# A change to a kernel

A Trainium2 kernel in raw Bass. Each change is traced through the code before it is run; then its result is given, and at the end why.

## The inputs

From the reference program:

~~~python
kernel_name = 'mk_prb_d1_jaxref_r8_8d8976'
~~~

The reference program's inputs, by name, type and shape:

~~~text
L0_attn_x: float32 [16, 256, 128]
L0_attn_Wq: float32 [1024, 128]
L0_attn_Wk: float32 [1024, 128]
L0_attn_Wv: float32 [1024, 128]
L0_attn_Wa: float32 [1024, 128]
L0_attn_ba: float32 [1024]
L0_attn_Wb: float32 [16, 128]
L0_attn_bb: float32 [16]
L0_attn_Wg: float32 [16, 128]
L0_attn_bg: float32 [16]
L0_attn_WaR: float32 [1024, 128]
L0_attn_baR: float32 [1024]
L0_attn_Wo: float32 [128, 1024]
L0_attn_ln_w: float32 [128]
L0_attn_ln_b: float32 [128]
L0_ffn_w1_w: float32 [512, 128]
L0_ffn_w1_s: float32 [512]
L0_ffn_w2_w: float32 [512, 128]
L0_ffn_w2_s: float32 [512]
L0_ffn_h1_w: float32 [512, 512]
L0_ffn_h1_s: float32 [512]
L0_ffn_h2_w: float32 [512, 512]
L0_ffn_h2_s: float32 [512]
L0_ffn_w3_w: float32 [128, 512]
L0_ffn_w3_s: float32 [128]
~~~

## The kernel

This version passes the check below. Parts that the changes do not touch are left out, as marked.

~~~python
import math
from contextlib import ExitStack
import numpy as np
import concourse.bass as bass
from concourse import mybir
F32 = mybir.dt.float32
I32 = mybir.dt.int32
ALU = mybir.AluOpType
ACT = mybir.ActivationFunctionType
AX = mybir.AxisListType
P = 128
B, T, DM = 16, 256, 128
H, DH = 16, 64
DI = H * DH
HID = 512
NBLK = B * T // P
QD = H // 4
NQ = B * QD
LAST = NQ - 1
C = 64
NCH = T // C
SUB = 32
MID = SUB // 2 - 1
BASE = 16
# ... lines 25 to 33 stand in the diff
OPS = 6
LANE_W = BASE * SUB
LANE_RUN = LANE_W - BASE
WCOLS = 5 * 256
KF_S, QF_S, KP_S, KF_R, QF_R = range(5)
M_ID, M_BD, M_TRI, M_Z0, M_Z1 = 0, 128, 256, 448, 480
NCONST = 512
LATE_COLS = 2 * 10 * (T - C) + 2 * T + 2 * 4 * (T - C) + 2 * NM * C + NM * SUB + 14 * P + 2 * T
SEMAPHORES = {
    "ld_const": "constants loaded", "ld_x0": "x of the first group loaded", "ld_x": "x of the other groups loaded",
    "ld_up": "weights and scales of FFN's first layer loaded", "ld_h1": "those of the second", "ld_h2": "those of the third", "ld_w3": "those of the last",
    "ld_small": "norm's affine, beta's, gamma's and the decays' biases, beta's and gamma's weights loaded",
    "dve_link": "VectorE's last step of the norms", "consts_set": "VectorE's small constants", "root_set": "ScalarE's first root",
    "stat_ready": "variances (first group, other groups, second norm)", "rstd_sq": "deviations", "xn_ready": "normed rows",
    "xnT_ps": "four norm tiles turned in PSUM", "xnT_sb": "they are in SBUF",
    "bg_ps": "beta's and gamma's products of 32 chunks", "bg_add": "their biases added", "bg_ready": "beta and gamma in place", "nba": "negated decay biases",
    "up_ps": "up and gate products of 128 hidden units", "silu_sb": "silu of the gate", "h1_sb": "hidden layer 1",
    "g1_ps": "products of layer 2", "g1_sb": "their gelu", "g2_ps": "products of layer 3", "g2_sb": "their gelu",
    "down_ps": "down products", "down_used": "they are scaled", "ffn_added": "acc holds them",
    "acc_init": "acc starts as x + norm(x)",
    "zeroed": "GpSimd's zeros", "ready": "buffers of attention hold their zeros",
    "x_zeroed": "x_dram holds zeros",
    "w_loaded": "projection weights", "wo_loaded": "rows of Wo",
# ... lines 57 to 63 stand in the diff
    "kdiag": "K^ of the own half", "kfar": "K^ of the first half for the second",
    "kk": "k's operands", "kp": "k's operands of the predictions", "qq": "q's operands", "kf": "k against the state", "ea1": "one over S's gate", "kfull": "operands against the state",
    "kend": "k decayed to the chunk's end", "k_out": "it is in DRAM", "k_in": "back with its halves of tokens on partitions (4 DMAs)", "kT": "turned",
    "pr_ps": "products in PSUM (6 a quad)", "pr_sb": "masked in SBUF (6 a quad)", "n_sb": "N times beta or gamma (2 a quad)",
    "n_out": "N's diagonal blocks in DRAM (8 DMAs a quad)", "n_in": "one block a lane (2 DMAs)",
    "lane_step": "GpSimd's steps of the substitution (LANE_STEPS a quad)",
    "x_out": "inverses of 16 in DRAM (2 DMAs)", "x_in": "on their blocks (4 DMAs)", "zt": "turned",
    "nx0": "N X in PSUM, level 0", "p0_sb": "negated in SBUF", "zd0": "times Z in PSUM", "z0": "Z's 32-blocks complete",
    "xc": "turned", "nx1": "N X in PSUM, level 1", "p1_sb": "negated in SBUF", "zd1": "times Z in PSUM", "z1": "Z complete",
    "sw_ps": "what S foretells (3)", "sw_sb": "right-hand side (3)", "sy_ps": "solved (4)", "sy_sb": "in SBUF (4)",
    "ss_ps": "S's update (3)", "ss_sb": "S after the chunk (3)", "sp_ps": "predictions (4)", "sr_sub": "v less prediction (4)", "r_sb": "clipped (4)",
    "rw_ps": "what R foretells (3)", "rw_sb": "right-hand side (3)", "ry_ps": "solved (4)", "ry_sb": "in SBUF (4)",
    "rs_ps": "R's update (3)", "rs_sb": "R after the chunk (3)", "o_ps": "outputs in PSUM", "o_sb": "in SBUF",
    "out_ps": "output projection in PSUM", "acc_add": "projection added", "stored": "a batch of the output in DRAM",
# ... lines 78 to 91 left out
def delta_rule_layer(nc, x, win, woT, wbg_in, bbg_in, nb_in, lnw, lnb,
                     w1T, w2T, h1T, h2T, w3T, s1, s2, sh1, sh2, s3, consts, out):
    ctx = ExitStack()
    with ctx:
        def sb(name, cols, dt=F32, rows=P):
            return ctx.enter_context(nc.sbuf_tensor(name, [rows, cols], dt))
        bank = [ctx.enter_context(nc.psum_tensor(f"bank{i}", [P, 512], F32)) for i in range(8)]
        s = {name: ctx.enter_context(nc.semaphore(name)) for name in SEMAPHORES}
        cst = sb("cst", NCONST)
        small = sb("small", 4)
        xhT = sb("xhT", B * T)
        nba = sb("nba", 4 * QD)
        lnp = sb("lnp", 2)
        bbg = sb("bbg", 4 * QD)
        acc = sb("acc", B * T)
        betas = sb("betas", NM * NQ)
# ... lines 108 to 114 left out
        with ExitStack() as px:
            def sx(name, cols):
                return px.enter_context(nc.sbuf_tensor(name, [P, cols], F32))
            xa = sx("xa", B * T)
            xc = sx("xc", B * T)
            sq = sx("sq", B * T)
# ... lines 121 to 128 left out
        wt = sb("wt", WCOLS)
        wo = sb("wo", 2 * DM)
        ea = sb("ea", 4 * T)
        with ExitStack() as pa:
# ... lines 133 to 146 left out
            bsum = sa("bsum", 16 * NQ)
            xnT = sa("xnT", B * T)
            silu = sa("silu", 4 * FFN_TOK)
        with ExitStack() as pb:
# ... lines 151 to 169 left out
            vt = ringb("vt", 3, 2 * T) + vt_late
            q = sbb("q", 2 * T)
            n2 = sbb("n2", 2 * T)
            kn = sbb("kn", 2 * T)
            ksq = kn
# ... lines 175 to 183 left out
            dec = ringb("dec", RING, NM)
# ... lines 185 to 191 left out
        PA0, PA1, PR0, PR1, IV, SB, RB, OB = bank
        hd = [slice(h * DH, (h + 1) * DH) for h in range(2)]
        def kqf(n, kind, p, c):
            o = (kind * 2 + p) * (T - C) + (c - 1) * C
            return KQF[n % RING][:, o:o + C]
# ... lines 197 to 206 left out
        def need(eng, name, value):
            if value > 0:
                eng.wait_ge(s[name], value)
        @block.sync
        def _(sp):
# ... lines 212 to 226 left out
            for h in range(2):
                sp.dma_start(bbg[hd[h], :], bbg_in[h].partition_broadcast(DH)).then_inc(s["ld_small"], 16)
            sp.dma_start(nba[:, :], nb_in).then_inc(s["ld_small"], 16)
            sp.wait_ge(s["ready"], 1)
            sp.dma_start(x_dram.rearrange("r e m a b -> (r e m) (a b)"), XF[:, :]).then_inc(s["x_zeroed"], 16)
            def load_weights(n):
                need(sp, "v_ps", n)
                sp.dma_start(wt[:, :], win[(n // B) * P:(n // B + 1) * P, :]).then_inc(s["w_loaded"], 16)
            def load_wo(n):
                need(sp, "out_ps", n)
                sp.dma_start(v3(wo[:, :], 2), woT[(n // B) * 2 * P:(n // B + 1) * 2 * P, :].rearrange("(p r) m -> r p m", p=2)).then_inc(s["wo_loaded"], 16)
# ... lines 238 to 282 left out
            def store(n):
                b = n % B
                need(sp, "acc_add", n + 1)
                sp.dma_start(out[b * T:(b + 1) * T, :].rearrange("(n p) m -> p n m", p=P), v3(acc[:, b * T:(b + 1) * T], 2)).then_inc(s["stored"], 16)
            def body(k):
# ... lines 288 to 290 left out
                if on(k + 4) and (k + 4) % B == 0:
                    load_weights(k + 4)
                if on(k) and (k) % B == 0:
                    load_wo(k)
                if on(k - 2) and k - 2 >= (QD - 1) * B:
# ... lines 296 to 306 left out
            sp.wait_ge(s["stored"], B * 16)
        @block.tensor
        def _(pe):
# ... lines 310 to 324 left out
            def beta_gamma(half):
# ... lines 326 to 329 left out
                for n in range(half * 32, half * 32 + 32):
                    for h in range(2):
                        ins = pe.matmul(bank[7][hd[h], (n % 32) * 16:(n % 32 + 1) * 16], xhT[:, n * C:(n + 1) * C], wbg[:, h * H:(h + 1) * H], start=True, stop=True)
# ... lines 333 to 381 left out
            for g in range(GROUPS):
# ... lines 383 to 387 left out
                elif 3 <= g <= 5:
                    turn_xh(3 * g - 9)
                elif g == 6:
# ... lines 391 to 394 left out
                elif 3 <= g <= 5:
# ... lines 396 to 399 left out
                elif 3 <= g <= 4:
                    turn_xh(3 * g - 7)
                elif g == 5:
# ... lines 403 to 407 left out
            def late_second(o):
                for k in range(4):
                    ins = pe.matmul(bank[4 + o][:, :], hw1[:, k * HID + o * P:k * HID + (o + 1) * P], hA[:, k * FFN_TOK:(k + 1) * FFN_TOK], start=(k == 0), stop=(k == 3))
                ins.then_inc(s["g1_ps"], 1)
            def late_third(o):
                pe.wait_ge(s["g1_sb"], 4 * GROUPS)
                for k in range(4):
                    ins = pe.matmul(bank[4 + o][:, :], hw2[:, k * HID + o * P:k * HID + (o + 1) * P], hB[:, k * FFN_TOK:(k + 1) * FFN_TOK], start=(k == 0), stop=(k == 3))
                ins.then_inc(s["g2_ps"], 1)
            def late_last(tb):
                pe.wait_ge(s["g2_sb"], 4 * GROUPS)
                for k in range(4):
                    ins = pe.matmul(bank[6][:, tb * P:(tb + 1) * P], hA[:, k * FFN_TOK + tb * P:k * FFN_TOK + (tb + 1) * P], w3[:, k * DM:(k + 1) * DM], start=(k == 0), stop=(k == 3))
                if tb == 3:
                    ins.then_inc(s["down_ps"], 1)
            def xh(n):
# ... lines 424 to 436 stand in the diff
                if n == 0:
                    late_second(0)
# ... lines 439 to 474 stand in the diff
                    for tb in range(4):
                        late_last(tb)
            def products(n, g):
                y, chunks = (0, (g,)) if g < NCH else (1, (2 * (g - NCH), 2 * (g - NCH) + 1))
                kinds, kq_first = (3, 0) if y == 0 else (2, 3)
                dst = (PR0, PR1)[g % 2]
                need(pe, "kp", n + 1)
# ... lines 482 to 488 stand in the diff
                        o = (ci * 2 + p) * kinds * C
                        for i in range(2):
                            for h in range(2):
                                rhs = v3(kq[hd[h], :], 5)[:, kq_first:kq_first + kinds, p * T + c * C + i * SUB:p * T + c * C + (i + 1) * SUB]
                                ins = pe.matmul(v3(dst[hd[h], o:o + kinds * C], kinds)[:, :, i * SUB:(i + 1) * SUB],
                                                Kt[hd[h], m * 96 + i * SUB:m * 96 + i * SUB + C], rhs, start=True, stop=True)
                ins.then_inc(s["pr_ps"], 1)
            def level0_nx(n):
# ... lines 497 to 502 left out
                for y in range(2):
                    for c in range(NCH):
                        for p in range(2):
                            m = y * 2 * NCH + c * 2 + p
                            for h in range(2):
                                ins = pe.matmul(IV[hd[h], m * SUB:(m + 1) * SUB], prod(n, y, c, p, 0)[hd[h], :],
                                                v4(XF[hd[h], :], NM, 2)[:, m, :, 0:BASE], start=True, stop=True)
                ins.then_inc(s["nx0"], 1)
            def level0_zd(n):
                need(pe, "p0_sb", n + 1)
                need(pe, "zt", n + 1)
                for m in range(NM):
                    for h in range(2):
                        ins = pe.matmul(IV[hd[h], m * SUB:(m + 1) * SUB], P0[hd[h], m * C:(m + 1) * C],
                                        v4(Zf[n % 2][hd[h], :], NM, 2)[:, m, :, BASE:], start=True, stop=True)
# ... lines 518 to 537 left out
            def s_w(n, c):
# ... lines 539 to 541 left out
                for p in range(2):
                    for h in range(2):
                        ins = pe.matmul(pc(SB, p)[hd[h], :], kqf(n, KF_S, p, c)[hd[h], :], pc(Sst[c % 2], p)[hd[h], :], start=True, stop=True)
                ins.then_inc(s["sw_ps"], 1)
            def s_y(n, c):
# ... lines 547 to 549 left out
                else:
                    need(pe, "vt_sb", n + 1)
                    need(pe, "z1", n + 1)
                    need(pe, "r_sb", 4 * n)
                    w = vt[n % RING][:, 0:P]
                for p in range(2):
                    for h in range(2):
                        ins = pe.matmul(SB[hd[h], P + p * DH:P + (p + 1) * DH], zf(n, 0, c, p)[hd[h], :], pc(w, p)[hd[h], :], start=True, stop=True)
                ins.then_inc(s["sy_ps"], 1)
            def s_s(n, c):
                need(pe, "sy_sb", 4 * n + c + 1)
                need(pe, "kT", n + 1)
                for p in range(2):
                    for h in range(2):
                        o = (p * 3 + c) * C
                        ins = pe.matmul(SB[hd[h], 2 * P + p * DH:2 * P + (p + 1) * DH], kendT[n % 2][hd[h], o:o + C], pc(yS[c % 2], p)[hd[h], :],
                                        start=True, stop=True)
                ins.then_inc(s["ss_ps"], 1)
            def s_o(n, c):
# ... lines 569 to 571 left out
                for p in range(2):
                    for h in range(2):
                        o = OB[hd[h], c * P + p * C:c * P + (p + 1) * C]
                        pe.matmul(o, pc(yS[c % 2], p)[hd[h], :], prod(n, 0, c, p, 1)[hd[h], :], start=(c == 0 and p == 0), stop=False, skip_group_check=True)
                    if c:
                        for h in range(2):
                            o = OB[hd[h], c * P + p * C:c * P + (p + 1) * C]
                            pe.matmul(o, pc(Sst[c % 2], p)[hd[h], :], kqf(n, QF_S, p, c)[hd[h], :], start=False, stop=False, skip_group_check=True)
            def s_p(n, c):
                need(pe, "sy_sb", 4 * n + c + 1)
                need(pe, "ss_sb", 3 * n + min(c + 1, 3))
                for p in range(2):
                    for h in range(2):
                        o = SB[hd[h], 3 * P + p * DH:3 * P + (p + 1) * DH]
                        ins = pe.matmul(o, prod(n, 0, c, p, 2)[hd[h], :], pc(yS[c % 2], p)[hd[h], :], start=True, stop=(c == 0), skip_group_check=True)
                    if c:
                        for h in range(2):
                            o = SB[hd[h], 3 * P + p * DH:3 * P + (p + 1) * DH]
                            ins = pe.matmul(o, kqf(n, KP_S, p, c)[hd[h], :], pc(Sst[c % 2], p)[hd[h], :], start=False, stop=True, skip_group_check=True)
                ins.then_inc(s["sp_ps"], 1)
            def r_w(n, c):
# ... lines 593 to 595 left out
                for p in range(2):
                    for h in range(2):
                        ins = pe.matmul(pc(RB, p)[hd[h], :], kqf(n, KF_R, p, c)[hd[h], :], pc(Rst[c % 2], p)[hd[h], :], start=True, stop=True)
                ins.then_inc(s["rw_ps"], 1)
            def r_y(n, c):
# ... lines 601 to 607 left out
                for p in range(2):
                    for h in range(2):
                        ins = pe.matmul(RB[hd[h], P + p * DH:P + (p + 1) * DH], zf(n, 1, c, p)[hd[h], :], pc(w, p)[hd[h], :], start=True, stop=True)
                ins.then_inc(s["ry_ps"], 1)
            def r_s(n, c):
                need(pe, "ry_sb", 4 * n + c + 1)
                need(pe, "kT", n + 1)
                for p in range(2):
                    for h in range(2):
                        o = (6 + p * 3 + c) * C
                        ins = pe.matmul(RB[hd[h], 2 * P + p * DH:2 * P + (p + 1) * DH], kendT[n % 2][hd[h], o:o + C], pc(yR[c % 2], p)[hd[h], :],
                                        start=True, stop=True)
                ins.then_inc(s["rs_ps"], 1)
            def r_o(n, c):
                need(pe, "ry_sb", 4 * n + c + 1)
                for p in range(2):
                    for h in range(2):
                        o = OB[hd[h], c * P + p * C:c * P + (p + 1) * C]
                        ins = pe.matmul(o, pc(yR[c % 2], p)[hd[h], :], prod(n, 1, c, p, 1)[hd[h], :], start=False, stop=(c == 0), skip_group_check=True)
                    if c:
                        for h in range(2):
                            o = OB[hd[h], c * P + p * C:c * P + (p + 1) * C]
                            ins = pe.matmul(o, pc(Rst[c % 2], p)[hd[h], :], kqf(n, QF_R, p, c)[hd[h], :], start=False, stop=True, skip_group_check=True)
                if c == 3:
                    ins.then_inc(s["o_ps"], 1)
            def project_out(n):
                need(pe, "o_sb", n + 1)
                need(pe, "wo_loaded", (n // B + 1) * 16)
                need(pe, "z1", min(n + 2, NQ))
                need(pe, "acc_add", n)
                for b in range(2):
                    for p in range(2):
                        ins = pe.matmul(IV[:, b * DM:(b + 1) * DM], oS[:, p * T + b * P:p * T + (b + 1) * P], wo[:, p * DM:(p + 1) * DM],
                                        start=(p == 0), stop=(p == 1))
                ins.then_inc(s["out_ps"], 1)
            def body(k):
# ... lines 644 to 647 left out
                if e:
                    level1_zd(k - 1)
                if f:
                    s_o(k - 2, 3)
                if l:
                    products(k + 1, 0)
                if f:
                    r_w(k - 2, 3)
                if e:
# ... lines 657 to 662 stand in the diff
                    r_y(k - 2, 3)
                if l:
                    products(k + 1, 1)
                if e:
                    s_p(k - 1, 0)
                if l:
                    products(k + 1, 2)
                if f:
                    r_o(k - 2, 2)
# ... lines 672 to 674 left out
                if f:
                    r_o(k - 2, 3)
                if l:
                    products(k + 1, 3)
                if e:
                    s_y(k - 1, 1)
                if l:
                    products(k + 1, 4)
                if e:
# ... lines 684 to 691 stand in the diff
                if l:
                    products(k + 1, 5)
# ... lines 694 to 709 stand in the diff
                if d:
# ... lines 711 to 718 stand in the diff
                    level0_zd(k)
                if e:
# ... lines 721 to 728 stand in the diff
                body(k)
        @block.vector
        def _(dve):
            chain = [0]
            def link(ins):
                chain[0] += 1
                ins.then_inc(s["dve_link"], 1)
                dve.wait_ge(s["dve_link"], chain[0])
            def norm(i, src, cen, tmp, dst, lo, hi):
                def n3(t):
                    return t[:, lo * DM:hi * DM].rearrange("p (n m) -> p n m", n=hi - lo)
                def bc(col):
                    return col.unsqueeze(2).to_broadcast([P, hi - lo, DM])
                mean, var, std, rstd = (st[:, k * NBLK + lo:k * NBLK + hi] for k in range(4))
                link(dve.tensor_reduce(mean, n3(src), axis=AX.X, op=ALU.add))
                link(dve.tensor_scalar(mean, mean, 1.0 / DM, None, ALU.mult))
                link(dve.tensor_tensor(n3(cen), n3(src), bc(mean), ALU.subtract))
                link(dve.tensor_tensor(n3(tmp), n3(cen), n3(cen), ALU.mult))
                link(dve.tensor_reduce(var, n3(tmp), axis=AX.X, op=ALU.add))
                dve.tensor_scalar(var, var, 1.0 / DM, None, ALU.mult).then_inc(s["stat_ready"], 1)
                dve.wait_ge(s["rstd_sq"], i + 1)
                link(dve.reciprocal(rstd, std))
                dve.tensor_tensor(n3(dst), n3(cen), bc(rstd), ALU.mult).then_inc(s["xn_ready"], 1)
            def hidden(g):
                for o in range(4):
# ... lines 754 to 757 left out
                    dve.scalar_tensor_tensor(out=hA[:, o * FFN_TOK:(o + 1) * FFN_TOK], in0=bank[2 * (o % 2) + 1][:, :], scalar=sc[:, 4 + o:5 + o],
                                             in1=silu[:, o * FFN_TOK:(o + 1) * FFN_TOK], op0=ALU.mult, op1=ALU.mult).then_inc(s["h1_sb"], 1)
# ... lines 760 to 764 left out
            def add_ffn(g):
                dve.wait_ge(s["ld_w3"], 16 * 2)
                dve.wait_ge(s["down_ps"], g + 1)
                dve.tensor_tensor(v3(dn[:, :], 4), v3(bank[6][:, :], 4), s3b[:, :].unsqueeze(1).to_broadcast([P, 4, DM]), ALU.mult).then_inc(s["down_used"], 1)
# ... lines 769 to 772 left out
            dve.memset(small[:, 0:1], 1.0)
            dve.memset(small[:, 1:2], 0.5 * NORM_SHIFT * math.log(2.0))
            dve.memset(small[:, 2:3], EPS).then_inc(s["consts_set"], 1)
# ... lines 776 to 778 left out
            for g in range(GROUPS):
                hidden(g)
                if g == 0:
                    dve.wait_ge(s["ld_x"], 16)
                    norm(1, xa, xc, sq, xc, 4, NBLK)
                    dve.wait_ge(s["xn_ready"], 2)
                    dve.tensor_tensor(acc[:, :], xa[:, :], xc[:, :], ALU.add).then_inc(s["acc_init"], 1)
                elif g == 1:
# ... lines 787 to 792 stand in the diff
                    add_bias(1)
                if g < GROUPS - 1:
                    add_ffn(g)
            dve.wait_ge(s["h1_sb"], 4 * GROUPS)
            dve.wait_ge(s["bg_ready"], 1)
            dve.wait_ge(s["ready"], 1)
            cum_m = cum[:, :].rearrange("p (m i t) -> p m i t", m=NM, i=2)
            def clamp_s(n):
                need(dve, "ea_sb", n + 1)
                dve.tensor_scalar(ea[:, 0:2 * T], ea[:, 0:2 * T], EXP_MAX, None, ALU.min).then_inc(s["cl_s"], 1)
# ... lines 803 to 817 stand in the diff
                    need(dve, "e_full", n)
                    need(dve, "dfar", n)
                o = slice(y * 2 * T, (y + 1) * 2 * T)
                dve.tensor_tensor_scan(cum[:, o], rst[:, :], dk[:, o], 0.0, ALU.mult, ALU.add).then_inc(s["cum"], 1)
            def from_anchors(n):
                need(dve, "cum", 2 * n + 2)
                cv = cum[:, :].rearrange("p (g t) -> p g t", t=SUB)
                dve.tensor_tensor(dk[:, 0:4 * T].rearrange("p (g t) -> p g t", t=SUB), cv,
# ... lines 826 to 828 left out
            def scale_blocks(n, y):
                need(dve, "pr_sb", OPS * n + (NCH, OPS)[y])
                nv = (AS, AR)[y][n % 3][:, :].rearrange("p (c r k t) -> p c r k t", c=NCH, r=2, t=C)[:, :, :, 0, :]
                bv = betas[:, n * NM + y * 8:n * NM + y * 8 + 8].rearrange("p (r c) -> p c r", r=2).unsqueeze(3).to_broadcast([P, NCH, 2, C])
                dve.tensor_tensor(nv, nv, bv, ALU.mult).then_inc(s["n_sb"], 1)
            def own_half(n):
                need(dve, "e_k", n + 1)
                need(dve, "kn", n + 1)
                need(dve, "pr_ps", OPS * n)
                need(dve, "kend", n)
                for y in range(2):
                    ins = dve.tensor_tensor(v4(Kt[:, y * 8 * 96:(y + 1) * 8 * 96], 8, 3)[:, :, 0:3:2, :], v4(ek[:, y * 2 * T:(y + 1) * 2 * T], 8, 2), v4(kn[:, :], 8, 2), ALU.mult)
                ins.then_inc(s["kdiag"], 1)
            def operands_k(n):
                need(dve, "e_rel", n + 1)
                need(dve, "kn", n + 1)
                need(dve, "pr_ps", OPS * n)
                dve.tensor_tensor(v3(kq[:, :], 5)[:, 0:4:3, :], v3(erel[:, :], 2), both(kn), ALU.mult).then_inc(s["kk"], 1)
            def operands_q(n):
                need(dve, "e_rel", n + 1)
                need(dve, "q_sb", n + 1)
                need(dve, "pr_ps", OPS * n)
                dve.tensor_tensor(v3(kq[:, :], 5)[:, 1:5:3, :], v3(erel[:, :], 2), both(q), ALU.mult).then_inc(s["qq"], 1)
            def operands_prev(n):
                need(dve, "kk", n + 1)
                kv = v3(kq[:, :], 5)
                dve.scalar_tensor_tensor(out=kv[:, 2], in0=ea[:, 0:2 * T], scalar=1.0, in1=kv[:, 0], op0=ALU.add, op1=ALU.mult).then_inc(s["kp"], 1)
            def mask_products(n, g):
                need(dve, "pr_ps", OPS * n + g + 1)
                src = (PR0, PR1)[g % 2]
# ... lines 859 to 863 left out
                dve.copy_predicated(v3(dst, reps), mask, v3(src[:, 0:reps * kinds * C], reps)).then_inc(s["pr_sb"], 1)
                if n == 0 and g == OPS - 1:
# ... lines 866 to 889 left out
            def s_right(n, c):
                need(dve, "sw_ps", 3 * n + c)
                dve.tensor_tensor(wS[c % 2][:, :], vt[n % RING][:, c * P:(c + 1) * P], SB[:, 0:P], ALU.subtract).then_inc(s["sw_sb"], 1)
            def s_state(n, c):
# ... lines 894 to 896 left out
                else:
                    need(dve, "ss_sb", 3 * n + c)
                    need(dve, "e_full", n + 1)
                    for p in range(2):
                        ins = dve.scalar_tensor_tensor(out=pc(Sst[(c + 1) % 2], p), in0=pc(Sst[c % 2], p), scalar=dec[n % RING][:, p * NCH + c:p * NCH + c + 1],
                                                       in1=SB[:, 2 * P + p * DH:2 * P + (p + 1) * DH], op0=ALU.mult, op1=ALU.add)
                    ins.then_inc(s["ss_sb"], 1)
            def s_clip(n, c):
                need(dve, "sp_ps", 4 * n + c + 1)
                left = SB[:, 3 * P:4 * P]
                dve.tensor_tensor(left, vt[n % RING][:, c * P:(c + 1) * P], left, ALU.subtract).then_inc(s["sr_sub"], 1)
# ... lines 908 to 913 left out
            def r_state(n, c):
# ... lines 915 to 917 left out
                else:
                    need(dve, "rs_sb", 3 * n + c)
                    need(dve, "e_full", n + 1)
                    for p in range(2):
                        o = (2 + p) * NCH + c
                        ins = dve.scalar_tensor_tensor(out=pc(Rst[(c + 1) % 2], p), in0=pc(Rst[c % 2], p), scalar=dec[n % RING][:, o:o + 1],
                                                       in1=RB[:, 2 * P + p * DH:2 * P + (p + 1) * DH], op0=ALU.mult, op1=ALU.add)
                    ins.then_inc(s["rs_sb"], 1)
            def s_solved(n, c):
                need(dve, "sy_ps", 4 * n + c + 1)
                bv = betas[:, n * NM + 0 + c:n * NM + 0 + c + 5:4]
                dve.tensor_tensor(v3(yS[c % 2][:, :], 2), v3(SB[:, P:2 * P], 2), bv.unsqueeze(2).to_broadcast([P, 2, DH]), ALU.mult).then_inc(s["sy_sb"], 1)
            def r_solved(n, c):
                need(dve, "ry_ps", 4 * n + c + 1)
                bv = betas[:, n * NM + 8 + c:n * NM + 8 + c + 5:4]
                dve.tensor_tensor(v3(yR[c % 2][:, :], 2), v3(RB[:, P:2 * P], 2), bv.unsqueeze(2).to_broadcast([P, 2, DH]), ALU.mult).then_inc(s["ry_sb"], 1)
            def add_out(n):
                need(dve, "out_ps", n + 1)
                need(dve, "acc_add", n)
                t = acc[:, (n % B) * T:(n % B + 1) * T]
                dve.tensor_tensor(t, t, IV[:, 0:T], ALU.add).then_inc(s["acc_add"], 1)
            def body(k):
# ... lines 940 to 968 left out
                    s_clip(k - 1, 3)
                if d:
                    level1(k)
                if a:
                    clamp_r(k + 3)
                if d:
                    s_solved(k, 0)
                if b:
# ... lines 977 to 984 stand in the diff
                    r_solved(k - 1, 3)
                if d:
                    s_clip(k, 0)
                if b:
                    mask_products(k + 2, 1)
                    mask_products(k + 2, 2)
                if d:
                    r_solved(k, 0)
# ... lines 993 to 1030 left out
        def _(pool):
# ... lines 1032 to 1038 left out
            def against_state(n):
                r = n % RING
                need(pool, "e_full", n + 1)
                need(pool, "kn", n + 1)
                need(pool, "q_sb", n + 1)
                need(pool, "o_ps", n - RING + 1)
# ... lines 1045 to 1050 left out
                pool.tensor_tensor(kv[:, KF_S:KF_R + 1:3], ef, late(kn), ALU.mult).then_inc(s["kf"], 1)
                pool.tensor_tensor(kv[:, QF_S:QF_R + 1:3], ef, late(q), ALU.mult)
                need(pool, "kf", n + 1)
                need(pool, "ea1", n + 1)
                pool.tensor_tensor(kv[:, KP_S], v3(ea1[:, :], 2), kv[:, KF_S], ALU.mult).then_inc(s["kfull"], 1)
            def far_half(n):
                need(pool, "e_k", n + 1)
                need(pool, "kn", n + 1)
                need(pool, "pr_ps", OPS * n)
                need(pool, "kend", n)
                pool.tensor_tensor(v4(Kt[:, :], 2, 8)[:, :, :, SUB:2 * SUB], v4(ek[:, 4 * T:6 * T], 2, 8),
                                   v3(kn[:, :], 8)[:, :, 0:SUB].unsqueeze(1).to_broadcast([P, 2, 8, SUB]), ALU.mult).then_inc(s["kfar"], 1)
            def small_inverses(n):
# ... lines 1064 to 1069 left out
                for m in range(BASE - 1):
# ... lines 1071 to 1073 left out
                    pool.tensor_tensor(tv, lane_n[:, m * SUB + m + 1:m * SUB + BASE].unsqueeze(2).to_broadcast([L, rows, m + 1]),
                                       xv[:, m, 0:m + 1].unsqueeze(1).to_broadcast([L, rows, m + 1]), ALU.mult).then_inc(s["lane_step"], 1)
# ... lines 1076 to 1104 left out
        def _(act):
# ... lines 1106 to 1109 left out
            act.activation(small[:, 3:4], small[:, 2:3], ACT.Sqrt, bias=small[:, 2:3]).then_inc(s["root_set"], 1)
            def roots(i, lo, hi):
                act.wait_ge(s["stat_ready"], i + 1)
                act.activation(st[:, 2 * NBLK + lo:2 * NBLK + hi], st[:, NBLK + lo:NBLK + hi], ACT.Sqrt, bias=small[:, 2:3]).then_inc(s["rstd_sq"], 1)
            def keep_xn(gr):
                act.wait_ge(s["xnT_ps"], gr + 1)
                act.activation(xnT[:, gr * 512:(gr + 1) * 512], bank[7][:, :], ACT.Copy).then_inc(s["xnT_sb"], 1)
            def keep_xh(gr):
                act.wait_ge(s["ld_small"], 16 * 6)
                act.wait_ge(s["xnT_ps"], 8 + gr + 1)
                act.activation(xhT[:, gr * 512:(gr + 1) * 512], bank[7][:, :], ACT.Identity, scale=lnp[:, 0:1], bias=lnp[:, 1:2]).then_inc(s["xnT_sb"], 1)
            def squash(half):
                act.wait_ge(s["bg_add"], half + 1)
                src = bsum[:, half * 512:(half + 1) * 512].rearrange("p (b c g r) -> p g b c r", b=B // 2, c=NCH, g=QD)
                dst = betas[:, :].rearrange("p (g b r c) -> p g b c r", g=QD, b=B, r=4)
                for g in range(QD):
                    ins = act.activation(dst[:, g, half * (B // 2):(half + 1) * (B // 2)], src[:, g], ACT.Sigmoid)
                if half:
                    ins.then_inc(s["bg_ready"], 1)
            def silus(g):
                for o in range(4):
                    act.wait_ge(s["up_ps"], 4 * g + o + 1)
                    act.activation(silu[:, o * FFN_TOK:(o + 1) * FFN_TOK], bank[2 * (o % 2)][:, :], ACT.Silu, scale=sc[:, o:o + 1]).then_inc(s["silu_sb"], 1)
            def gelus(g, layer):
                for o in range(4):
                    act.wait_ge(s[("g1_ps", "g2_ps")[layer]], 4 * g + o + 1)
                    act.activation((hB, hA)[layer][:, o * FFN_TOK:(o + 1) * FFN_TOK], bank[4 + o % 2][:, :], ACT.Gelu,
                                   scale=sc[:, 8 + 4 * layer + o:9 + 4 * layer + o]).then_inc(s[("g1_sb", "g2_sb")[layer]], 1)
# ... lines 1138 to 1142 left out
            for g in range(GROUPS):
# ... lines 1144 to 1146 left out
                elif 3 <= g <= 5:
# ... lines 1148 to 1156 left out
                elif 3 <= g <= 5:
                    keep_xh(3 * g - 8)
                elif g == 6:
                    squash(0)
                if g == 0:
                    act.wait_ge(s["ld_h2"], 16 * 2)
                gelus(g, 1)
                if g <= 2:
                    keep_xn(3 * g + 1)
                elif 3 <= g <= 4:
                    keep_xh(3 * g - 7)
# ... lines 1168 to 1178 stand in the diff
                    need(act, name, n)
                act.activation(ksq[:, :], PA0[:, :], ACT.Square).then_inc(s["k_sq"], 1)
            def copy_q(n):
                need(act, "q_ps", n + 1)
                need(act, "qq", n)
                need(act, "kfull", n)
                act.activation(q[:, :], PA1[:, :], ACT.Copy).then_inc(s["q_sb"], 1)
            def gate(n, y):
                need(act, ("a_ps", "r_ps")[y], n + 1)
                if y == 0:
                    need(act, "kp", n)
# ... lines 1190 to 1196 stand in the diff
            def gate_inverse(n):
                need(act, "cl_s", n + 1)
                need(act, "kfull", n)
                act.activation(v3(ea1[:, :], 2), v3(ea[:, 0:2 * T], 2)[:, :, C:], ACT.Identity, bias=small[:, 0:1]).then_inc(s["ea1"], 1)
            def log_decay(n, y):
                need(act, ("cl_s", "cl_r")[y], n + 1)
                need(act, "zd0", n - 2)
# ... lines 1204 to 1211 stand in the diff
                need(act, "v_ps", n + 1)
# ... lines 1213 to 1219 stand in the diff
                need(act, "ss_sb", 3 * (n - RING + 1))
                need(act, "rs_sb", 3 * (n - RING + 1))
                act.activation(dec[n % RING][:, :], v3(cum[:, :], NM)[:, :, C - 1], ACT.Exp, scale=-1.0)
                act.activation(v3(efull[:, :], 4), v3(cum[:, :], 4)[:, :, C:], ACT.Exp, scale=-1.0).then_inc(s["e_full"], 1)
            def from_anchor(n):
                need(act, "dm", n + 1)
                need(act, "kp", n)
                need(act, "qq", n)
                act.activation(erel[:, :], dk[:, 0:4 * T], ACT.Exp, scale=-1.0).then_inc(s["e_rel"], 1)
            def to_anchor(n):
# ... lines 1230 to 1233 left out
                act.activation(ek[:, :], dk[:, :], ACT.Exp).then_inc(s["e_k"], 1)
            def to_end(n):
# ... lines 1236 to 1238 left out
                for m in range(4):
                    for c in range(3):
                        o = (m * NCH + c) * 96 + SUB
                        ins = act.activation(v4(kend[:, :], 2, 12)[:, :, m * 3 + c], v3(Kt[:, o:o + C], 2), ACT.Copy,
                                             scale=ek[:, 6 * T + m * NCH + c:6 * T + m * NCH + c + 1])
                ins.then_inc(s["kend"], 1)
            def level0(n):
                need(act, "nx0", n + 1)
                need(act, "e_k", min(n + 3, NQ))
                need(act, "e_rel", min(n + 3, NQ))
                act.activation(v4(P0[:, 0:NM * C], NM, 2)[:, :, :, 0:BASE], v4(IV[:, :], NM, 2), ACT.Copy, scale=-1.0).then_inc(s["p0_sb"], 1)
            def level1(n):
# ... lines 1251 to 1253 left out
                act.activation(P1[:, :], IV[:, :], ACT.Copy, scale=-1.0).then_inc(s["p1_sb"], 1)
            def copy_out(n):
                need(act, "o_ps", n + 1)
                need(act, "out_ps", n)
                act.activation(oS[:, :].rearrange("p (r c t) -> p c r t", r=2, c=NCH), v4(OB[:, :], NCH, 2), ACT.Copy).then_inc(s["o_sb"], 1)
            def body(k):
# ... lines 1260 to 1273 left out
                    level1(k)
                if a:
                    gate(k + 3, 1)
                    log_decay(k + 3, 1)
                    norms(k + 3)
                if e:
                    copy_out(k - 1)
                if b:
                    to_end(k + 2)
# ... lines 1283 to 1288 stand in the diff
    import concourse.bacc as _bacc
    from concourse import mybir as _mybir
    from concourse.bass_utils import run_bass_kernel_spmd as _run
    a = {k.removeprefix("L0_"): np.asarray(w) for k, w in inputs.items()}
    arrays = {
        "x": a["attn_x"].reshape(B * T, DM),
        "win": np.concatenate(
            [a[f"attn_{w}"].reshape(QD, 4 * DH, DM).transpose(0, 2, 1) for w in ("Wq", "Wk", "Wa", "WaR")]
            + [a["attn_Wv"].reshape(QD, 2, 2, DH, DM).transpose(0, 4, 2, 1, 3).reshape(QD, DM, 4 * DH)], axis=2).reshape(QD * DM, WCOLS),
# ... lines 1298 to 1314 left out
    out = nc.dram_tensor("out_y", (B * T, DM), F32, kind="ExternalOutput").ap()
    delta_rule_layer(nc, *args, out)
    r = _run(nc, [feed], core_ids=[0])
    return r.results[0]["out_y"].reshape(B, T, DM)
~~~

## The check

Each version is built for the chip and then run in the instruction-level simulator with its race detector on. The run must end, and the outputs must be finite and agree with the reference within bounds. A version can fail by a data race, a semaphore race, a deadlock, NaN or inf, wrong values, a read of memory that it has not written, or a refusal by the build. The simulator fills memory that was never written with NaN and refuses most reads of bytes that still belong to an earlier tile.

## Change 1, to the kernel above

~~~diff
--- before.py
+++ after.py
@@ -25,9 +25,11 @@
 NM = 2 * NCH * 2
 RING = 4
 EPS = 1e-5
-NORM_MIN2 = 1e-24
 NORM_SHIFT = 20
 EXP_MAX = 180.0
+RN_MAX = 1e12
+LN_FLOOR = 1e-30
+LN_EXP_SET = 6
 FFN_TOK = 512
 GROUPS = B * T // FFN_TOK
 LANE_STEPS = 2 * (BASE - 1) + 1
@@ -57,7 +59,7 @@
     "k_ps": "k in PSUM", "q_ps": "q in PSUM", "a_ps": "S's decay gate in PSUM", "n2_ps": "squared norms", "r_ps": "R's decay gate in PSUM",
     "v_ps": "v in PSUM, tokens on partitions", "k_sq": "squares of k", "q_sb": "q in SBUF", "ea_sb": "exp(-z) of S", "er_sb": "exp(-z) of R",
     "cl_s": "S's held in range", "cl_r": "R's held in range", "ls_sb": "log decays of S", "lr_sb": "log decays of R",
-    "n2_cl": "squared norms held above the floor", "rn_ln": "their logarithms", "rn_sb": "one over the norms",
+    "rn_ln": "their logarithms", "rn_sb": "one over the norms",
     "kn": "normed k", "cum": "running sums of log decays within a chunk (2)", "dm": "sums from the anchors",
     "dfar": "first halves' sums from the second anchor, and second anchor to chunk's end", "vt_sb": "v in SBUF",
     "e_rel": "decays from the anchor", "e_k": "decays to the anchor", "e_full": "decays from the chunk's begin, and of the chunk",
@@ -424,13 +426,15 @@
                 return xhT[:, (n % B) * T:(n % B + 1) * T]
             def wcol(kind, p):
                 return wt[:, kind * 256 + p * P:kind * 256 + (p + 1) * P]
-            def project_kq(n):
+            def project_k(n):
                 need(pe, "w_loaded", (n // B + 1) * 16)
                 need(pe, "kn", n)
-                need(pe, "vt_sb", n)
                 for p in range(2):
                     ins = pe.matmul(PA0[:, p * T:(p + 1) * T], wcol(1, p), xh(n), start=True, stop=True)
                 ins.then_inc(s["k_ps"], 1)
+            def project_q(n):
+                need(pe, "w_loaded", (n // B + 1) * 16)
+                need(pe, "rn_ln", n)
                 for p in range(2):
                     ins = pe.matmul(PA1[:, p * T:(p + 1) * T], wcol(0, p), xh(n), start=True, stop=True)
                 ins.then_inc(s["q_ps"], 1)
@@ -439,36 +443,42 @@
                 elif n == 1:
                     late_third(0)
             def project_a(n):
-                need(pe, "q_sb", n + 1)
+                need(pe, "w_loaded", (n // B + 1) * 16)
+                if n < 2:
+                    need(pe, "ea_sb", n)
+                else:
+                    need(pe, "pr_sb", OPS * (n - 2) + OPS - 1)
                 for p in range(2):
-                    ins = pe.matmul(PA1[:, p * T:(p + 1) * T], wcol(2, p), xh(n), start=True, stop=True)
+                    ins = pe.matmul(PR0[:, p * T:(p + 1) * T], wcol(2, p), xh(n), start=True, stop=True)
                 ins.then_inc(s["a_ps"], 1)
                 if n == 0:
                     late_second(1)
                 elif n == 1:
                     late_third(1)
+            def project_r(n):
+                need(pe, "w_loaded", (n // B + 1) * 16)
+                need(pe, "pr_sb", OPS * (n - 2) + OPS)
+                need(pe, "vt_sb", n)
+                for p in range(2):
+                    ins = pe.matmul(PR1[:, p * T:(p + 1) * T], wcol(3, p), xh(n), start=True, stop=True)
+                ins.then_inc(s["r_ps"], 1)
+                if n == 0:
+                    late_second(2)
+                elif n == 1:
+                    late_third(2)
             def norms(n):
                 need(pe, "k_sq", n + 1)
-                need(pe, "er_sb", n + 1)
+                need(pe, "q_sb", n + 1)
                 pe.matmul(PA1[:, :], cst[:, M_BD:M_BD + P], ksq[:, :], start=True, stop=True).then_inc(s["n2_ps"], 1)
                 if n == 0:
                     late_second(3)
                 elif n == 1:
                     late_third(3)
-            def project_r(n):
-                need(pe, "ea_sb", n + 1)
-                for p in range(2):
-                    ins = pe.matmul(PA1[:, p * T:(p + 1) * T], wcol(3, p), xh(n), start=True, stop=True)
-                ins.then_inc(s["r_ps"], 1)
-                if n == 0:
-                    late_second(2)
-                elif n == 1:
-                    late_third(2)
             def project_v(n):
-                need(pe, "n2_cl", n + 1)
+                need(pe, "er_sb", n + 1)
                 for c in range(NCH):
                     for h in range(2):
-                        ins = pe.matmul(PA1[hd[h], c * P:(c + 1) * P], xh(n)[:, c * C:(c + 1) * C], wt[:, 4 * 256 + h * P:4 * 256 + (h + 1) * P],
+                        ins = pe.matmul(PR1[hd[h], c * P:(c + 1) * P], xh(n)[:, c * C:(c + 1) * C], wt[:, 4 * 256 + h * P:4 * 256 + (h + 1) * P],
                                         start=True, stop=True)
                 ins.then_inc(s["v_ps"], 1)
                 if n == 1:
@@ -482,7 +492,12 @@
                 need(pe, "qq", n + 1)
                 need(pe, "kdiag", n + 1)
                 need(pe, "kfar", n + 1)
-                need(pe, "pr_sb", OPS * n + g - 1)
+                if g == 0:
+                    need(pe, "ea_sb", min(n + 2, NQ))
+                elif g == 1:
+                    need(pe, "vt_sb", min(n + 2, NQ))
+                else:
+                    need(pe, "pr_sb", OPS * n + g - 1)
                 for ci, c in enumerate(chunks):
                     for p in range(2):
                         m = (y * 2 + p) * NCH + c
@@ -657,6 +672,7 @@
                     s_y(k - 1, 0)
                 if b:
                     norms(k + 2)
+                    project_v(k + 2)
                 if e:
                     s_s(k - 1, 0)
                 if f:
@@ -684,8 +700,6 @@
                     s_o(k - 1, 0)
                     s_s(k - 1, 1)
                     r_s(k - 1, 0)
-                if f:
-                    project_out(k - 2)
                 if e:
                     s_p(k - 1, 1)
                     r_w(k - 1, 1)
@@ -694,16 +708,19 @@
                 if e:
                     r_o(k - 1, 0)
                     s_w(k - 1, 2)
-                if b:
-                    project_v(k + 2)
                 if e:
                     s_y(k - 1, 2)
                     s_o(k - 1, 1)
                     r_y(k - 1, 1)
                     s_s(k - 1, 2)
                     s_o(k - 1, 2)
+                if f:
+                    project_out(k - 2)
                 if a:
-                    project_kq(k + 3)
+                    project_k(k + 3)
+                    project_q(k + 3)
+                    project_a(k + 3)
+                    project_r(k + 3)
                 if e:
                     r_s(k - 1, 1)
                     s_p(k - 1, 2)
@@ -711,8 +728,6 @@
                     level0_nx(k)
                 if e:
                     r_w(k - 1, 2)
-                if a:
-                    project_a(k + 3)
                 if e:
                     s_w(k - 1, 3)
                 if d:
@@ -721,8 +736,6 @@
                     r_y(k - 1, 2)
                     s_y(k - 1, 3)
                     r_o(k - 1, 1)
-                if a:
-                    project_r(k + 3)
                 if d:
                     level1_nx(k)
             for k in range(-3, LAST + 3):
@@ -787,6 +800,8 @@
                     dve.wait_ge(s["acc_init"], 1)
                     norm(2, xc, sq, xa, sq, 0, NBLK)
                     dve.wait_ge(s["ld_small"], 16 * 6)
+                    dve.wait_ge(s["root_set"], 1)
+                    dve.memset(small[:, 3:4], LN_FLOOR)
                     dve.tensor_scalar(nba[:, :], nba[:, :], -1.0, None, ALU.mult).then_inc(s["nba"], 1)
                 elif g == 6:
                     add_bias(0)
@@ -803,15 +818,11 @@
             def clamp_r(n):
                 need(dve, "er_sb", n + 1)
                 dve.tensor_scalar(ea[:, 2 * T:], ea[:, 2 * T:], EXP_MAX, None, ALU.min).then_inc(s["cl_r"], 1)
-            def clamp_norms(n):
-                need(dve, "n2_ps", n + 1)
-                need(dve, "kn", n)
-                dve.tensor_scalar(n2[:, :], PA1[:, :], NORM_MIN2, None, ALU.max).then_inc(s["n2_cl"], 1)
             def norm_k(n):
                 need(dve, "rn_sb", n + 1)
                 need(dve, "kfull", n)
                 need(dve, "kfar", n)
-                dve.tensor_tensor(kn[:, :], PA0[:, :], n2[:, :], ALU.mult).then_inc(s["kn"], 1)
+                dve.scalar_tensor_tensor(out=kn[:, :], in0=n2[:, :], scalar=RN_MAX, in1=PA0[:, :], op0=ALU.min, op1=ALU.mult).then_inc(s["kn"], 1)
             def running_sums(n, y):
                 need(dve, ("ls_sb", "lr_sb")[y], n + 1)
                 if y == 0:
@@ -977,8 +988,6 @@
                     mask_products(k + 2, 0)
                 if e:
                     r_right(k - 1, 3)
-                if a:
-                    clamp_norms(k + 3)
                 if d:
                     s_state(k, 0)
                 if e:
@@ -1168,11 +1177,14 @@
             act.wait_ge(s["h1_sb"], 4 * GROUPS)
             act.wait_ge(s["ready"], 1)
             act.wait_ge(s["nba"], 1)
+            def load_ln_exp():
+                act.add_instruction(mybir.InstLoadActFuncSet(act_func_set_id=LN_EXP_SET, name=nc.get_next_instruction_name()))
             def late_gelus(layer):
                 for o in range(4):
                     act.wait_ge(s[("g1_ps", "g2_ps")[layer]], 4 * (GROUPS - 1) + o + 1)
                     act.activation((hB, hA)[layer][:, o * FFN_TOK:(o + 1) * FFN_TOK], bank[4 + o][:, :], ACT.Gelu,
                                    scale=sc[:, 8 + 4 * layer + o:9 + 4 * layer + o]).then_inc(s[("g1_sb", "g2_sb")[layer]], 1)
+                load_ln_exp()
             def squares(n):
                 need(act, "k_ps", n + 1)
                 for name in ("kfull", "kfar", "kdiag", "kk"):
@@ -1190,7 +1202,7 @@
                     need(act, "kfull", n)
                 for p in range(2):
                     col = (n // B) * 4 + y * 2 + p
-                    ins = act.activation(ea[:, (y * 2 + p) * T:(y * 2 + p + 1) * T], PA1[:, p * T:(p + 1) * T], ACT.Exp, scale=-1.0, bias=nba[:, col:col + 1])
+                    ins = act.activation(ea[:, (y * 2 + p) * T:(y * 2 + p + 1) * T], (PR0, PR1)[y][:, p * T:(p + 1) * T], ACT.Exp, scale=-1.0, bias=nba[:, col:col + 1])
                 ins.then_inc(s[("ea_sb", "er_sb")[y]], 1)
                 if n < 2 and y == 1:
                     late_gelus(n)
@@ -1204,8 +1216,9 @@
                 o = slice(y * 2 * T, (y + 1) * 2 * T)
                 act.activation(dk[:, o], ea[:, o], ACT.Ln, bias=small[:, 0:1]).then_inc(s[("ls_sb", "lr_sb")[y]], 1)
             def norms(n):
-                need(act, "n2_cl", n + 1)
-                act.activation(n2[:, :], n2[:, :], ACT.Ln, scale=float(2 ** NORM_SHIFT)).then_inc(s["rn_ln"], 1)
+                need(act, "n2_ps", n + 1)
+                need(act, "kn", n)
+                act.activation(n2[:, :], PA1[:, :], ACT.Ln, scale=float(2 ** NORM_SHIFT), bias=small[:, 3:4]).then_inc(s["rn_ln"], 1)
                 need(act, "rn_ln", n + 1)
                 act.activation(n2[:, :], n2[:, :], ACT.Exp, scale=-0.5, bias=small[:, 1:2]).then_inc(s["rn_sb"], 1)
             def copy_v(n):
@@ -1213,7 +1226,7 @@
                 need(act, "sr_sub", 4 * (n - RING + 1))
                 if n == 3:
                     act.wait_ge(s["ffn_added"], GROUPS)
-                act.activation(vt[n % RING][:, :], PA1[:, :], ACT.Copy).then_inc(s["vt_sb"], 1)
+                act.activation(vt[n % RING][:, :], PR1[:, :], ACT.Copy).then_inc(s["vt_sb"], 1)
             def from_begin(n):
                 need(act, "cum", 2 * n + 2)
                 need(act, "kfull", n)
@@ -1283,6 +1296,7 @@
                 if a:
                     from_begin(k + 3)
                     to_anchor(k + 3)
+            load_ln_exp()
             for k in range(-3, LAST + 3):
                 body(k)
 def kernel(**inputs):
~~~

### Trace

1. The diff, hunk by hunk.
- Constants: `NORM_MIN2` goes; `RN_MAX`, `LN_FLOOR` and `LN_EXP_SET` come.
- Semaphores: `n2_cl` goes.
- PE: `project_kq` splits into `project_k` (PA0) and `project_q` (PA1, waits `rn_ln`).
- PE: `project_a` moves to PR0 and `project_r` to PR1. `norms` waits `q_sb`. `project_v` moves to PR1 and waits `er_sb`.
- `products`: g=0 waits `ea_sb` at n+2, g=1 waits `vt_sb` at n+2, others wait `pr_sb` as before.
- PE `body`: `project_v(k + 2)` goes up beside `norms(k + 2)`; `project_out` goes down; the four projections stand together.
- DVE: `small[:, 3:4]` is set to `LN_FLOOR`; `clamp_norms` is removed; `norm_k` takes a min with `RN_MAX`.
- ACT: explicit table loads; `gate` reads PR0/PR1; `norms` reads PA1 with the floor as bias; `copy_v` reads PR1.

2. Does any wait on `n2_cl` survive? Its users were PE `project_v`, DVE `clamp_norms` and ACT `norms`; all three are rewritten in the diff. The printed text holds no other.

3. `small[:, 3:4]`: is it written before the new bias read, and after the old user? ScalarE writes it with `.then_inc(s["root_set"], 1)`, and DVE does `dve.wait_ge(s["root_set"], 1)` before the memset. The following `nba` instruction on the same FIFO engine increments `nba`, and ScalarE does `act.wait_ge(s["nba"], 1)` before its bodies. That covers it.

4. `norm_k` operands: `in0=n2` in SBUF, `in1=PA0` in PSUM. The Trainium skill's PSUM page allows a VectorE instruction at most one tensor input from PSUM, and this has one. ACT `norms` reads PA1 into SBUF, which is legal. A zero square gives Ln(1e-30), then a finite value held at 1e12, so no inf arises.

5. PA1: `project_q(n)` waits `rn_ln` n, so the squared norms of n-1 have been read. `norms(n)` waits `q_sb` n+1, so q has been read. Both readers are covered. PA0: `project_k(n)` waits `kn` n, the reader of k of n-1.

6. PR0: `project_a(3)` in body 0 waits `pr_sb` 6*1+5=11, so masks g=0..4 of quad 1 are done and g=4 is PR0's last. Next, `products(2,0)` in body 1 waits `ea_sb` 4, the gate of n=3. PR1: `project_r(3)` waits `pr_sb` 12 and `vt_sb` 3; `project_v(3)` waits `er_sb` 4; `products(2,1)` waits `vt_sb` 4. Bank safety is sound. At the start, `late_second(0)` reads all of hA ahead of `project_a(0)`; the line that waits for hA is left out.

7. `late_gelus(0)` in ACT body -3 needs four `g1_ps`, the last from PE `norms(0)` in body -2. That one waits `k_sq` 1 and `q_sb` 1, independent of the gelus. `project_v(0)` waits `er_sb` 1, which `gate` increments before `late_gelus`. No cycle at the start.

8. The new wait at g=1 of `products` needs its producer traced. `need(pe, "vt_sb", min(n + 2, NQ))` with n=k+1 in PE body k asks for `vt_sb` k+3, which is `copy_v(k+2)`. PE has issued `project_v(k + 2)` before it in the same body. The question is where `copy_v(k+2)` stands in ScalarE's queue.

9. The call of `copy_v` lies in the lines left out, but its place can be bounded. `copy_v(n)` waits `v_ps` n+1, `project_v(n)` waits `er_sb` n+1, and that increment comes from `gate(n, 1)`. ScalarE calls `gate(k + 3, 1)` in body k, so for n in body n-3, right after `level1(k)`. Everything after it in that body is printed: `log_decay`, `norms`, `copy_out(k - 1)`, `to_end(k + 2)`, then `from_begin(k + 3)` and `to_anchor(k + 3)`. None is `copy_v`, and the printed parts of those functions do not call it. So `copy_v(n)` stands in body n-2 or later, behind the `copy_out` of body n-3. Earlier it could not stand, for it would then wait on a gate behind itself.

10. With numbers: `copy_v(4)` is in ScalarE body 2 or later, behind `copy_out(0)` in body 1 (`if e: copy_out(k - 1)`, k=1). `copy_out(0)` does `need(act, "o_ps", n + 1)`, that is `o_ps` ≥ 1. Who increments it? Only `r_o(n, 3)`: `if c == 3: ins.then_inc(s["o_ps"], 1)`. For quad 0, PE calls `r_o(k - 2, 3)` at k=2.

11. PE body 2 in order: `products(3, 0)`, `r_w(0, 3)`, `s_y(1, 0)`, `norms(4)`, `project_v(4)`, `s_s(1, 0)`, `r_y(0, 3)`, `products(3, 1)`, `s_p(1, 0)`, `products(3, 2)`, `r_o(0, 2)`, left-out lines, `r_o(0, 3)`. `products(3, 1)` waits `vt_sb` ≥ min(5, 64)=5, the increment of `copy_v(4)`.

12. The cycle closes: PE halts at `products(3, 1)` for `copy_v(4)`; ScalarE halts at `copy_out(0)` for `o_ps` 1; that needs `r_o(0, 3)`, queued on PE behind `products(3, 1)`. Waits are met in each engine's order, since the Trainium skill gives ScalarE a strict FIFO and TensorE's matmuls program order; only LDWEIGHTS is pulled ahead.

13. Was this cycle in the earlier form? There `products(k+1, 1)` waited `pr_sb` 6n where it now waits `vt_sb`, and `project_v(k + 2)` followed `products(k + 1, 5)`, hence after `r_o(k - 2, 3)`. `copy_out(0)` was therefore satisfied before `copy_v(4)` was needed. The new wait at g=1 makes the cycle.

14. Does one body earlier also stick? `products(2, 1)` in PE body 1 needs `copy_v(3)`; ScalarE body 0 has `copy_out(-1)`, off. So, as far as the printed lines show, the run reaches body 2.

15. Other places: `project_out(k-2)` waits `z1` k, and `level1_zd(k - 1)` stands at the body's start. The IV waits in `level0_nx` are left out. `LN_EXP_SET = 6` cannot be checked from the printed lines; the Trainium skill names a set with both exp and ln but not its number.

16. Forecast: PSUM ownership looks sound, but the wait for `vt_sb` in `products(n, 1)` closes a loop through `copy_out` and `r_o(·, 3)`, on every schedule and first in PE body 2. A hang is expected; the table id is a lesser doubt.

Verdict before the run: it deadlocks (chance of passing: 6 in 100).

### Result

The version deadlocked.

~~~text
DeadlockException: Deadlock detected!
simulate(): machine quiescent with 39 timeline(s) still parked — deadlock:
  Core 0: DVE waits for PE, PE waits for ACT, ACT waits for DVE.
  Core 0: DVE is stuck at I-34739 (CopyPredicated, kernel.py:875): pr_ps (Sem172) is 1 and must be >= 2. PE I-3294 (Matm
~~~

## Trying a fix

DVE's line: `mask_products(0, 1)` finds `pr_ps` 1 and needs 2. The text is cut inside PE's line. `products(0, 1)` waits for `vt_sb` 2, so for `copy_v(1)`. By step 9 that stands in ScalarE's body -1 or later, behind `from_begin(1)`, which wants `cum` 4. VectorE's sums of quad 1 likely follow `mask_products(0, 1)` in its body -2, closing the loop four bodies before step 14's. The change's `vt_sb` wait at g=1, forced by v in PR1, set it off. A repair can take v out of the bank that products need: PA1 is free after `rn_ln`, keeps `project_v` early, and `project_q` waits for `vt_sb`. PR1 then needs only `er_sb`. Also, quad 63 has no following projection to carry the `pr_sb` waits, so g=0 and g=1 get them back.

~~~diff
--- before.py
+++ after.py
@@ -435,5 +435,5 @@
             def project_q(n):
                 need(pe, "w_loaded", (n // B + 1) * 16)
-                need(pe, "rn_ln", n)
+                need(pe, "vt_sb", n)
                 for p in range(2):
                     ins = pe.matmul(PA1[:, p * T:(p + 1) * T], wcol(0, p), xh(n), start=True, stop=True)
@@ -459,5 +459,5 @@
                 need(pe, "w_loaded", (n // B + 1) * 16)
                 need(pe, "pr_sb", OPS * (n - 2) + OPS)
-                need(pe, "vt_sb", n)
+                need(pe, "er_sb", n)
                 for p in range(2):
                     ins = pe.matmul(PR1[:, p * T:(p + 1) * T], wcol(3, p), xh(n), start=True, stop=True)
@@ -476,8 +476,8 @@
                     late_third(3)
             def project_v(n):
-                need(pe, "er_sb", n + 1)
+                need(pe, "rn_ln", n + 1)
                 for c in range(NCH):
                     for h in range(2):
-                        ins = pe.matmul(PR1[hd[h], c * P:(c + 1) * P], xh(n)[:, c * C:(c + 1) * C], wt[:, 4 * 256 + h * P:4 * 256 + (h + 1) * P],
+                        ins = pe.matmul(PA1[hd[h], c * P:(c + 1) * P], xh(n)[:, c * C:(c + 1) * C], wt[:, 4 * 256 + h * P:4 * 256 + (h + 1) * P],
                                         start=True, stop=True)
                 ins.then_inc(s["v_ps"], 1)
@@ -496,7 +496,6 @@
                     need(pe, "ea_sb", min(n + 2, NQ))
                 elif g == 1:
-                    need(pe, "vt_sb", min(n + 2, NQ))
-                else:
-                    need(pe, "pr_sb", OPS * n + g - 1)
+                    need(pe, "er_sb", min(n + 2, NQ))
+                need(pe, "pr_sb", OPS * n + g - 1)
                 for ci, c in enumerate(chunks):
                     for p in range(2):
@@ -1227,5 +1226,5 @@
                 if n == 3:
                     act.wait_ge(s["ffn_added"], GROUPS)
-                act.activation(vt[n % RING][:, :], PR1[:, :], ACT.Copy).then_inc(s["vt_sb"], 1)
+                act.activation(vt[n % RING][:, :], PA1[:, :], ACT.Copy).then_inc(s["vt_sb"], 1)
             def from_begin(n):
                 need(act, "cum", 2 * n + 2)
~~~

`products(0, 1)` now needs `er_sb` 2, which `gate(1, 1)` gives before `from_begin(1)` and which `clamp_r(1)` already awaits ahead of the masks. PA1 passes from q to squared norms to v, each behind its reader. `project_v` waits for `rn_ln`, whose producers need nothing later on PE. Open risks are the left-out places of `add_out` and mask 5, since `project_out` and `project_r` moved against the S and R steps, and the table number. A pass is somewhat more likely than not. Chance of passing: 66 in 100.

The patched version deadlocked.

~~~text
DeadlockException: Deadlock detected!
simulate(): machine quiescent with 42 timeline(s) still parked — deadlock:
  core 0 I-169: parked on SemWait { wait: SyncWait { sync_type: semaphore, id: 174, ant_name: Some("n_sb"), wait_mode: sem_ge_imm, wait_value: Some(8), wait_reg: None }, receive_overhead_ns: 0 }
  core 0 I-35150: parked on SemWait { wait: SyncWait { sync_type: semaphore, id: 207, ant_name: Some("out_ps"), wait_mode: sem_ge_imm, wait_value: Some(1), wait_reg: None }, receive_overhead_ns: 7 }
  core 0 I-35152: parked on DeviceAcquire { device: Engine { engine: DVE, component: WAIT_STAGE }, role: OTHER, parts: DeviceParts { mask: 65535, mode: 0 } }
  core 0 I-35154: parked on DeviceAcquire { device: Engine { engine: DVE, component: WAIT_STAGE }, role: OTHER, parts: DeviceParts { mask: 65535, mode: 0 } }
[cut]
~~~

### A second try, on top of the first

The first fault is gone: the run now reaches quad 0's output; another fault that it hid now shows. One parked wait wants `out_ps` 1, and VectorE's later instructions queue at its WAIT_STAGE, so it is `add_out(0)`. The wait for `n_sb` 8 is quad 3's second scaling, likely behind it; the list is cut. `out_ps` 1 comes from `project_out(0)`. Change 1 moved that in PE body 2 from before `s_p(1, 1)` to after `s_o(1, 2)`, behind `products(3, 5)`, which needs `pr_sb` 22, and `s_s(1, 2)`, which needs `sy_sb` 7. At least one is made by VectorE likely after `add_out(0)`, so both engines wait. A repair can issue `project_out` before those waits. Its old place does, and `r_o(0, 3)` already precedes it there; VectorE's order stays untouched.

~~~diff
--- before.py
+++ after.py
@@ -700,4 +700,6 @@
                     s_s(k - 1, 1)
                     r_s(k - 1, 0)
+                if f:
+                    project_out(k - 2)
                 if e:
                     s_p(k - 1, 1)
@@ -714,6 +716,4 @@
                     s_s(k - 1, 2)
                     s_o(k - 1, 2)
-                if f:
-                    project_out(k - 2)
                 if a:
                     project_k(k + 3)
~~~

At its old place `project_out(0)` needs `o_sb` 1 from `copy_out(0)`, which follows `r_o(0, 3)`, and the products ahead of `r_o(0, 3)` no longer await anything that stands behind `copy_out(0)`; `add_out(0)` can then run. The moved projections keep a risk: `project_r(4)` waits for `pr_sb` 24 ahead of `r_s(1, 1)`, and the left-out place of mask 5 decides it. The earlier `v` hand-over likely has mask 5 done by then. The table number also remains unchecked, so a pass is likely, not sure. Chance of passing: 70 in 100.

The patched version passed the check.

The run confirms that both loops are gone, and step 15's table number did no harm in the simulator; the patched version was not run on a chip. It cures both faults. It gives up v in PR1 and `project_out`'s later place, and `project_q` again waits for the v copy. The restored `pr_sb` waits were not tested alone. The first try's "four bodies before step 14's" is three on PE, from -1 to 2. The second guessed at left-out lines for `add_out`'s place, and the cut message does not show which of the crossed waits held PE. Its `project_r(4)` should be `project_r(5)`: that is the one in body 2 ahead of `r_s(1, 1)`, and it waits for `pr_sb` 24, while `project_r(4)` waits for 18.

## Why change 1 failed

The rule comes from the code: each engine meets its waits in queue order, so a wait must not need, even through other engines, work that its own engine does only after that wait. Before the change `products(0, 1)` waited `pr_sb` at 0, so not at all, and v used PA1.

The placement of mask and sums that the first try called likely can be tied down further. The missing count of `cum` needs `lr_sb` 2, so `log_decay(1, 1)` and before it `clamp_r(1)`, and no line between `clamp_r(k + 3)` and `mask_products(k + 2, 1)` calls `running_sums`.

The second fault follows the same rule from the producer's side. An instruction moved later in its queue passes every wait it crosses on to its readers. If a reader's engine makes one of those counts after the reader, both engines stop. The old place of `project_out(k - 2)`, ahead of `s_p(k - 1, 1)`, had kept those waits behind it.

A chip would hang too: no schedule satisfies these waits, since ScalarE and VectorE take their queues in strict order and TensorE its matmuls in program order.

The trace in hindsight. The forecast of a hang was right. Step 8 decided it by finding the wait on `vt_sb`, but the loop reported is another one, through VectorE's mask, not through `copy_out`.

Step 14, "the run reaches body 2", is false: PE stops at `products(0, 1)` in body -1. Step 16, "first in PE body 2", fails likewise. Step 7, "No cycle at the start", holds for the gelus only. Step 12's `products(3, 1)` was never reached in the version traced; that loop follows from the printed order, not from a run. Step 14 tested only `copy_out` and passed over `from_begin(k + 3)`, whose `cum` wait is printed.

Step 15 named one wait of `project_out`, but not who waits for `out_ps`, and so missed the second fault.

Step 6's "Bank safety is sound" left out the last quad: no projection of a quad 64 waits for the masks of quad 62, and the changed `products(63, 0)` and `products(63, 1)` had no `pr_sb` wait of their own. Whether another wait covered this is not shown. The patched version kept PR0 and PR1 for the gates, with those waits back, and passed the race detector. It also kept `LN_EXP_SET`, which did no harm in the simulator.

To carry over. When a product is moved to another bank and guarded by a wait on a later pipeline stage's copy, list every wait queued ahead of that copy on its engine, from the first trip on, and check that none needs work that is queued behind the new wait, or behind something which that wait holds on another engine. When an instruction is moved later in its queue, check the waits it now stands behind against what its readers' engines do after reading it.
